# A change to a kernel

A Trainium2 kernel in raw Bass. Each change is traced through the code before it is run; then its result is given, and at the end why.

## The inputs

The reference program's inputs, by name, type and shape:

~~~text
x: float32 [4, 512, 512]
cond_2048: float32 [4, 512]
L0_attn_wq: float32 [512, 512]
L0_attn_wk: float32 [128, 512]
L0_attn_wv: float32 [128, 512]
L0_attn_wo: float32 [512, 512]
L0_cond2_W_ih: float32 [512, 1536]
L0_cond2_W_hh: float32 [512, 1536]
L0_cond2_b_ih: float32 [1536]
L0_cond2_b_hh: float32 [1536]
L0_ffn_gate_w: float32 [16, 512]
L0_ffn_w1: bfloat16 [16, 352, 512]
L0_ffn_w2: bfloat16 [16, 512, 352]
L0_ffn_w3: bfloat16 [16, 352, 512]
L0_ffn_sw1: bfloat16 [704, 512]
L0_ffn_sw2: bfloat16 [512, 704]
L0_ffn_sw3: bfloat16 [704, 512]
~~~

## The kernel

This version passes the check below. Parts that the changes do not touch are left out, as marked.

~~~python
from contextlib import ExitStack
import concourse.bass as bass
from concourse import mybir
P = 128
B, S, D = 4, 512, 512
NKV, G, HD = 8, 4, 16
E, TOPI, SI = 16, 352, 704
KT = D // P
ST = S // P
QT = NKV * G // 4
M3 = 3 * D // P
TB = 64
NBLK = S // TB
TOK = B * TB
ROWS = E * TOPI + SI
NCH = -(-ROWS // P)
PAIRS = TB // 2
SHARED, LOW = 32, 64
HALF = 2.0 ** 15
QS = 2.0 ** -4
CREDIT = 1
COLS, HALFC = 32, 16
ALU = mybir.AluOpType
ACT = mybir.ActivationFunctionType
AX = mybir.AxisListType
F32 = mybir.dt.float32
F16 = mybir.dt.float16
BF16 = mybir.dt.bfloat16
def build(nc, a):
    with ExitStack() as ctx:
        def keep(name, shape, dt):
            return ctx.enter_context(nc.sbuf_tensor(name, shape, dt))
        ps = ctx.enter_context(nc.psum_tensor("ps", [P, 8, 512], F32))
        x2T = keep("x2T", [P, KT, B, S], F32)
        whh = keep("whh", [P, 2, KT, 3 * D], F16)
        bias = keep("bias", [P, 2, M3], F32)
        gi_dram = nc.dram_tensor("gi_scratch", (NBLK, P, M3, B, TB), F32, kind="Internal").ap()
        nc.disable_value_cache = True
        attention(nc, a, ps, x2T, whh, bias, gi_dram)
        scan_and_ffn(nc, a, ps, x2T, whh, bias, gi_dram)
def attention(nc, a, ps, x2T, whh, bias, gi_dram):
    with ExitStack() as ctx:
        def sb(name, shape, dt):
            return ctx.enter_context(nc.sbuf_tensor(name, shape, dt))
        def sem(name):
            return ctx.enter_context(nc.semaphore(name))
        stage = sb("stage", [P, M3 * D], F32)
        wih = sb("wih", [P, 2, M3, KT, P], F16)
        sgq = sb("sgq", [P, KT, QT, P], F16)
        sgk = sb("sgk", [P, KT, 2, P], F16)
        sgv = sb("sgv", [P, KT, P], F16)
        sgo = sb("sgo", [P, QT, D], F16)
        sums = sb("sums", [P, 4], F32)
        wsc = sb("wsc", [P, 4], F32)
        cs = sb("cs", [P, 2], F32)
        ones = sb("ones", [P, P], F32)
        negI = sb("negI", [P, P], F16)
        mask = sb("mask", [P, 2, P], F16)
        sel = sb("sel", [P, 32, P], F16)
        cst = sb("cst", [P, 8], F32)
        xT = sb("xT", [P, KT, S], F32)
        grid = sb("grid", [P, D], F32)
        dist = sb("dist", [P, KT, D], F32)
        pairs = sb("pairs", [P, 2, 2, KT, S], F16)
        pairW, pairU = pairs[:, 0], pairs[:, 1]
        pairO = pairs[:].rearrange("p a s k t -> p (a s k t)").rearrange("p (s k t) -> p s k t", s=2, k=QT)
        pairX = sb("pairX", [P, 2, KT, S], F16)
        kq = sb("kq", [P, 2, 2, S], F16)
        qd = sb("qd", [P, 2, S], F16)
        qq = sb("qq", [P, QT, S], F16)
        va = sb("va", [P, ST, NKV, 2 * HD], F32)
        mx = sb("mx", [P, ST, QT * 4], F32)
        nm = sb("nm", [P, ST, QT * 4], F16)
        nmT = sb("nmT", [P, S], F16)
        ident = sb("ident", [P, P], F16)
        prob = sb("prob", [P, 3, 2, S], F32)
        den, rec, on = dist[:, 0], dist[:, 1], dist[:, 2:4]
        gis = stage
        w_in, w_cast, w_sign, w_free = sem("w_in"), sem("w_cast"), sem("w_sign"), sem("w_free")
        summed, total = sem("summed"), sem("total")
        grid_done, passed = sem("grid_done"), sem("passed")
        const_in, x_in, ready, ones_set = sem("const_in"), sem("x_in"), sem("ready"), sem("ones_set")
        dve_step, hat_abs, hat_done, hat_hi, hat_lo = (
            sem("dve_step"), sem("hat_abs"), sem("hat_done"), sem("hat_hi"), sem("hat_lo"))
        x_hi, x_lo = sem("x_hi"), sem("x_lo")
        job_done = sem("job_done")
        hi_done, lo_done = sem("hi_done"), sem("lo_done")
# ... lines 88 to 94 left out
        JOBS = G0 + M3
        LOWS = KT + 2 + QT
        GROUPS = QT * ST * 2
# ... lines 98 to 100 left out
        def job_bank(n):
            return ps[:, 4 + n % 2, :]
# ... lines 103 to 142 left out
        def _(act):
# ... lines 144 to 151 left out
            for n, (w, sg, size) in enumerate(pieces):
                act.wait_ge(w_in, 16 * (n + 3))
                flat = sg[:].rearrange("p a b c -> p (a b c)") if len(sg.shape) == 4 else sg[:].rearrange("p a b -> p (a b)")
                nc.scalar.activation(flat, stage[:, 0:size], ACT.Sign).then_inc(w_sign, 1)
            with act.Fori(0, B) as b:
# ... lines 157 to 198 left out
        def _(dve):
# ... lines 200 to 209 left out
            for n, (w, sg, size) in enumerate(pieces):
                dve.wait_ge(w_sign, n + 1)
                nc.vector.tensor_reduce(sums[:, n:n + 1], stage[:, 0:size], AX.X, ALU.add,
                                        apply_absolute_value=True).then_inc(w_free, 1)
            dve.wait_ge(w_free, 6)
            nc.vector.tensor_copy(wsc[:], sums[:]).then_inc(summed, 1)
# ... lines 216 to 219 left out
            def link(ins):
                setup[0] += 1
                ins.then_inc(dve_step, 1)
                dve.wait_ge(dve_step, setup[0])
            for n, count in enumerate((2 * D * D, 2 * P * D, P * D, D * D)):
                link(nc.vector.tensor_scalar(wsc[:, n:n + 1], ps[:, 7, n:n + 1], 1.0 / count, 1e-5, ALU.mult, ALU.max))
            link(nc.vector.tensor_tensor(cs[:, 0:1], wsc[:, 0:1], wsc[:, 1:2], ALU.mult))
            link(nc.vector.tensor_scalar(cs[:, 0:1], cs[:, 0:1], HD ** -0.5 / (QS * QS), None, ALU.mult))
            link(nc.vector.tensor_tensor(cs[:, 1:2], wsc[:, 2:3], wsc[:, 3:4], ALU.mult))
            nc.vector.tensor_copy(wsc[:, 0:2], cs[:]).then_inc(ready, 1)
            FIRST = setup[0]
            STEPS = 2 + 2 * QT
            with dve.Fori(0, B) as b:
                done = [0]
                def step(ins):
                    done[0] += 1
                    ins.then_inc(dve_step, 1)
                    dve.wait_ge(dve_step, b * STEPS + FIRST + done[0])
                dve.wait_ge(x_in, b * 32 + 32)
                step(nc.vector.tensor_scalar(grid[:], grid[:], 1.0, 0.5, ALU.add, ALU.mult))
                step(nc.vector.tensor_scalar(grid[:], grid[:], float(D - 1), 0.0, ALU.mult, ALU.max))
                nc.vector.tensor_scalar(grid[:], grid[:], float(D - 1), None, ALU.min).then_inc(grid_done, 1)
                dve.wait_ge(x_hi, b + 1)
                nc.vector.tensor_tensor(pairX[:, 1], xT[:], pairX[:, 0], ALU.subtract).then_inc(x_lo, 1)
                dve.wait_ge(hat_hi, b + 1)
                nc.vector.tensor_tensor(pairW[:, 1], dist[:], pairW[:, 0], ALU.subtract).then_inc(hat_lo, 1)
                for n in range(LOWS):
                    job = n if n < KT + 2 else n + 2
                    dve.wait_ge(hi_done, b * LOWS + n + 1)
                    dve.wait_ge(job_done, b * JOBS + job + 1 + CREDIT)
                    if n < KT:
                        last = nc.vector.tensor_tensor(pairU[:, 1, n], job_bank(job), pairU[:, 0, n], ALU.subtract)
                    elif n < KT + 2:
                        last = nc.vector.scalar_tensor_tensor(out=kq[:, 1, n - KT], in0=job_bank(job), scalar=QS,
                                                              in1=kq[:, 0, n - KT], op0=ALU.mult, op1=ALU.subtract)
                    else:
                        q = n - KT - 2
                        last = nc.vector.scalar_tensor_tensor(out=qq[:, q], in0=job_bank(job), scalar=QS,
                                                              in1=qd[:, q % 2], op0=ALU.mult, op1=ALU.add)
                    last.then_inc(lo_done, 1)
                for g in range(GROUPS):
# ... lines 261 to 266 left out
                dve.wait_ge(max_done, (b + 1) * GROUPS)
                nc.vector.tensor_scalar(nm[:], mx[:], -1.0, None, ALU.mult).then_inc(nm_done, 1)
                dve.wait_ge(nm_turned, b + 1)
                nc.vector.tensor_copy(nmT[0:32, :], ps[0:32, 6, 0:S // 2].bitcast(F16)).then_inc(nmT_done, 1)
                for t in range(QT):
# ... lines 272 to 276 left out
                    if t >= 2:
                        dve.wait_ge(o_lo, b * QT + t - 1)
                    nc.vector.tensor_tensor(on[:, t % 2], po, rec, ALU.mult).then_inc(on_done, 1)
                    dve.wait_ge(on_done, b * QT + t + 1 + CREDIT)
                for n in range(KT):
                    dve.wait_ge(job_done, b * JOBS + O0 + n + 1 + CREDIT)
                    nc.vector.scalar_tensor_tensor(out=x2T[:, n, bass.ds(b, 1), :].rearrange("p o s -> p (o s)"),
                                                   in0=job_bank(O0 + n), scalar=cs[:, 1:2], in1=xT[:, n],
                                                   op0=ALU.mult, op1=ALU.add).then_inc(x2_done, 1)
                for n in range(KT):
                    dve.wait_ge(x2_hi, b * KT + n + 1)
# ... lines 288 to 291 left out
        def _(pe):
            pe.sem_inc(job_done, CREDIT)
            pe.wait_ge(summed, 1)
            pe.wait_ge(ones_set, 1)
            pe.matmul(ps[:, 7, 0:4], ones[:], wsc[:], start=True, stop=True).then_inc(total, 1)
            pe.wait_ge(ready, 4)
            pe.wait_ge(const_in, 6 * 16)
            with pe.Fori(0, B) as b:
                def open_job(n):
# ... lines 301 to 309 left out
                    elif last < G0:
                        pe.wait_ge(x2_done, b * KT + last - O0 + 1 + CREDIT)
                    else:
                        pe.wait_ge(gi_done, b * M3 + last - G0 + 1 + CREDIT)
                def product(out, pairs, last_sem=None):
                    for i, (l, r) in enumerate(pairs):
                        mm = pe.matmul(out, l, r, start=(i == 0), stop=(i == len(pairs) - 1))
                    return mm
# ... lines 318 to 327 left out
                for n in range(2):
                    open_job(V0 + n)
                    for t in range(2):
                        at = (2 * n + t) * P
                        for k in range(KT):
                            for u in range(2):
                                mm = pe.matmul(job_bank(V0 + n)[:, t * P:(t + 1) * P], pairU[:, u, k, at:at + P], sgv[:, k],
                                               start=(t + k + u == 0), stop=(k == KT - 1 and u == 1), skip_group_check=True)
                    mm.then_inc(job_done, 1)
                for n in range(QT):
# ... lines 338 to 340 left out
                for g in range(GROUPS):
# ... lines 342 to 344 left out
                    if g >= 2:
                        pe.wait_ge(max_done, b * GROUPS + g - 1)
                    else:
                        pe.wait_ge(exp_done, b * GROUPS + CREDIT)
                    at = slice(st * P, (st + 1) * P)
                    for jj in range(2):
                        pe.matmul(ps[:, set_ + jj, at], negI[:], mask[:, 0], start=True, stop=False, skip_group_check=True)
                    for kk in range(2):
                        for jj in range(2):
                            r = slice(32 * (2 * (g % 2) + jj), 32 * (2 * (g % 2) + jj) + 32)
                            mm = pe.matmul(ps[:, set_ + jj, 0:(st + 1) * P], qq[r, tile, at], kq[r, kk, half, 0:(st + 1) * P],
                                           start=False, stop=(kk == 1), skip_group_check=True)
                    mm.then_inc(s_full, 1)
                pe.wait_ge(nm_done, b + 1)
# ... lines 359 to 362 left out
                def heads_out(g):
# ... lines 364 to 366 left out
                    if g % (2 * ST) == 0:
                        if tile >= 2:
                            pe.wait_ge(on_done, b * QT + tile - 1 + CREDIT)
                        else:
                            pe.wait_ge(on_done, b * QT + CREDIT)
                    for jj in range(2):
                        j = 2 * (g % 2) + jj
                        mm = pe.matmul(ps[32 * j:32 * j + 32, 6 + tile % 2, tt * P:S], va[:, tt, 4 * half + j],
                                       prob[:, g % 3, jj, tt * P:S], start=(tt == 0), stop=(tt == ST - 1), skip_group_check=True)
                    mm.then_inc(pv_done, 1)
                for g in range(GROUPS):
# ... lines 378 to 383 left out
                    for jj in range(2):
                        h = 4 * tile + 2 * (g % 2) + jj
                        pe.matmul(ps[:, set_ + jj, at], negI[:], mask[:, 1], start=True, stop=False, skip_group_check=True)
                        pe.matmul(ps[:, set_ + jj, tt * P:S], sel[:, h], nmT[:, tt * P:S], start=False, stop=False,
                                  skip_group_check=True)
                    for kk in range(2):
                        for jj in range(2):
                            r = slice(32 * (2 * (g % 2) + jj), 32 * (2 * (g % 2) + jj) + 32)
                            mm = pe.matmul(ps[:, set_ + jj, tt * P:S], kq[r, kk, half, at], qq[r, tile, tt * P:S],
                                           start=False, stop=(kk == 1), skip_group_check=True)
                    mm.then_inc(s_full, 1)
                    if g >= 1:
# ... lines 396 to 406 left out
def scan_and_ffn(nc, a, ps, x2T, whh, bias, gi_dram):
    with ExitStack() as ctx:
        def sb(name, shape, dt):
            return ctx.enter_context(nc.sbuf_tensor(name, shape, dt))
        def sem(name):
            return ctx.enter_context(nc.semaphore(name))
# ... lines 413 to 433 left out
        sg = sb("sg", [P, 2, TOK], F32)
        up1 = sb("up1", [P, TOK], F32)
        up2 = sb("up2", [P, TOK], F32)
        hidf = sb("hidf", [P, TOK], F32)
        hid = sb("hid", [P, 2, TOK], F16)
        xo = sb("xo", [P, KT, B, TB], F32)
# ... lines 440 to 442 left out
        identf = sb("identf", [P, P], F32)
        zero = sb("zero", [P, 512], F16)
        logit = sb("logit", [P, 2, E], F32)
        score = sb("score", [P, 2, E], F32)
# ... lines 447 to 455 left out
        h_ready, r_done, z_done, n_done = sem("h_ready"), sem("r_done"), sem("z_done"), sem("n_done")
        r_turned, z_turned, n_turned, n_scaled = sem("r_turned"), sem("z_turned"), sem("n_turned"), sem("n_scaled")
# ... lines 458 to 461 left out
        wsb_done = sem("wsb_done")
        sg_done, gated, hidf_done, hid_hi, hid_lo, hid_zero = (
            sem("sg_done"), sem("gated"), sem("hidf_done"), sem("hid_hi"), sem("hid_lo"), sem("hid_zero"))
        hf_ready, logit_done, logit_ready, scored, rstep = (
            sem("hf_ready"), sem("logit_done"), sem("logit_ready"), sem("scored"), sem("rstep"))
# ... lines 467 to 469 left out
        RB, ZB, NB, WB, YB, LB = 0, 1, 2, 4, 5, 7
        UB = (3, LB)
        hi, lo = hcur[:, :, 0:B], hcur[:, :, HALFC:HALFC + B]
        def parts_of(tile):
            return tile.rearrange("p k (s c) -> p k c s", c=HALFC)[:, :, 0:B]
        DOWNS = NCH + 1
        NINIT = 5
        FIRST_UP = 1
        GATED0 = 3
        GI_HALF = TB // 2
        LEAD, LAST = 2, PAIRS - 1
        MID = PAIRS // 2 - 1
        CEND = LEAD + NCH // 2
# ... lines 483 to 490 left out
            def gi_half(blk, half):
                t = slice(half * GI_HALF, (half + 1) * GI_HALF)
                sp.dma_start(gi[:, :, :, t], gi_dram[bass.ds(blk, 1), :, :, :, t].rearrange("o p m b t -> p (o m) b t")).then_inc(gi_in[half], 16)
            def w13_load(f, k, u):
                sp.wait_ge(up_done, f * NCH + k + CREDIT)
                sp.dma_start(w13[:, u], a["w13"][bass.ds(k, 1)].rearrange("o p (w k i) -> p (o w) k i", w=2, k=KT)).then_inc(w13_in[u], 16)
            def w2_load(f, k, u):
                sp.wait_ge(down_done, f * DOWNS + k + CREDIT)
                sp.dma_start(w2[:, u], a["w2"][bass.ds(k, 1)].rearrange("o p d -> p (o d)")).then_inc(w2_in[u], 16)
            def chunks(f):
                w13_load(f, 0, 0)
                with sp.Fori(0, NCH // 2 - 1) as i:
                    w13_load(f, 2 * i + 1, 1)
                    w2_load(f, 2 * i, 0)
                    w13_load(f, 2 * i + 2, 0)
                    w2_load(f, 2 * i + 1, 1)
                w13_load(f, NCH - 1, 1)
                w2_load(f, NCH - 2, 0)
                w2_load(f, NCH - 1, 1)
# ... lines 510 to 525 left out
        def _(pool):
# ... lines 527 to 531 left out
            nc.gpsimd.memset(w2[:], 0.0).then_inc(init, 1)
            nc.gpsimd.memset(zero[:], 0.0).then_inc(init, 1)
            pool.wait_ge(h_zero, 2)
            def gates(t, u):
                nc.gpsimd.tensor_copy(turn[:, u, :, :, 3 * HALFC:3 * HALFC + B].rearrange("p g k b -> p (g k) b"),
                                      gi[:, :, :, bass.ds(t, 1)].rearrange("p m b t -> p m (b t)")).then_inc(gates_set, 1)
            def copy_states(g, t):
                pool.wait_ge(h_ready, g + 2)
                pool.sem_inc(passed, 1)
                nc.gpsimd.tensor_copy(hb[:, :, :, :, bass.ds(t, 1)].rearrange("p s k b t -> p k s (b t)"),
                                      hcur[:].rearrange("p k (s c) -> p k s c", c=HALFC)[:, :, :, 0:B]).then_inc(copied, 1)
            def low_half(c):
                pool.wait_ge(hid_hi, c + 1)
                nc.gpsimd.tensor_tensor(hid[:, 1], hidf[:], hid[:, 0], ALU.subtract).then_inc(hid_lo, 1)
            def steps(blk, i0, i1, chunk):
                with pool.Fori(i0, i1) as i:
                    for u in range(2):
                        gates(2 * i + u + 1, 1 - u)
                        copy_states(blk * TB + 2 * i + u, 2 * i + u)
                        if chunk:
                            low_half((blk - 1) * NCH + 2 * (i - LEAD) + u)
            def first_gates(blk):
                pool.wait_ge(gi_in[0], blk * 16 + 16)
                pool.wait_ge(n_ready, blk * TB)
                pool.sem_inc(passed, 1)
                gates(0, 0)
            def second_half(blk):
                pool.wait_ge(gi_in[1], blk * 16 + 16)
                pool.sem_inc(passed, 1)
            def last_pair(blk):
                gates(TB - 1, 1)
                copy_states(blk * TB + TB - 2, TB - 2)
                copy_states(blk * TB + TB - 1, TB - 1)
            def clear_hidden(f):
                pool.wait_ge(hf_ready, f + 1)
                pool.wait_ge(down_done, f * DOWNS + CREDIT)
                pool.sem_inc(passed, 1)
                nc.gpsimd.memset(hid[:], 0.0).then_inc(hid_zero, 1)
            pool.wait_ge(gi_in[0], 16)
            gates(0, 0)
            steps(0, 0, MID, False)
            second_half(0)
            steps(0, MID, LAST, False)
            last_pair(0)
            with pool.Fori(1, NBLK) as blk:
                first_gates(blk)
                clear_hidden(blk - 1)
                steps(blk, 0, LEAD, False)
                steps(blk, LEAD, MID, True)
                second_half(blk)
                steps(blk, MID, CEND, True)
                steps(blk, CEND, LAST, False)
                last_pair(blk)
            clear_hidden(NBLK - 1)
        @block.scalar
        def _(act):
            act.sem_inc(out_done, 16)
            act.sem_inc(wsb_done, CREDIT)
            act.wait_ge(init_in, 5 * 16)
            nc.scalar.activation(score[:], ne[:], ACT.Sigmoid).then_inc(init, 1)
            def gate(c, u):
                act.wait_ge(gated, 2 * c - 1 + GATED0)
                act.wait_ge(weighed, c + 1)
                nc.scalar.copy(wsb[:], ps[:, WB, 0:TOK]).then_inc(wsb_done, 1)
                act.wait_ge(up_done, c + 1 + FIRST_UP + CREDIT)
                nc.scalar.activation(sg[:, u], ps[:, UB[u], 0:TOK], ACT.Sigmoid).then_inc(sg_done, 1)
            def high_half(c, downs):
                act.wait_ge(down_done, downs + CREDIT)
                act.wait_ge(hidf_done, c + 1 + CREDIT)
                nc.scalar.copy(hid[:, 0], hidf[:]).then_inc(hid_hi, 1)
            def early(g, c=None, downs=None):
                act.wait_ge(ur_ready, g + 1)
                nc.scalar.activation(r[:], ur[:], ACT.Sigmoid).then_inc(r_ready, 1)
                if c is not None:
                    high_half(c, downs)
                act.wait_ge(uz_ready, g + 1)
                nc.scalar.activation(omz[:], uz[:], ACT.Sigmoid, scale=-1.0).then_inc(z_ready, 1)
                nc.scalar.activation(z[:], uz[:], ACT.Sigmoid).then_inc(z_ready, 1)
            def late(g):
                act.wait_ge(n_ready, g + 1)
                nc.scalar.activation(cand[:], npre[:], ACT.Tanh).then_inc(cand_ready, 1)
            def steps(blk, i0, i1, chunk):
                with act.Fori(i0, i1) as i:
                    for u in range(2):
                        g = blk * TB + 2 * i + u
                        k = 2 * (i - LEAD) + u
                        late(g)
                        if chunk:
                            gate((blk - 1) * NCH + k, u)
                            early(g + 1, (blk - 1) * NCH + k, (blk - 1) * DOWNS + k + 1)
                        else:
                            early(g + 1)
            def score_experts(f):
                act.wait_ge(logit_ready, f + 1)
                nc.scalar.activation(score[:], logit[:], ACT.Sigmoid).then_inc(scored, 1)
            def weights_high(f):
                act.wait_ge(turned, f + 1)
                nc.scalar.copy(dwT[0:E], ps[0:E, LB, 128:128 + TOK]).then_inc(dwT_hi, 1)
            def send(f):
                act.wait_ge(out_ready, f + 1 + CREDIT)
                act.dma_start(a["out"][bass.ds(f, 1)].rearrange("o p n -> p (o n)"),
                              xo[:].rearrange("p k b t -> p (k b t)")).then_inc(out_done, 16)
            early(0)
            steps(0, 0, LAST, False)
            late(TB - 2)
            early(TB - 1)
            late(TB - 1)
            with act.Fori(1, NBLK) as blk:
                g = blk * TB
                early(g)
                late(g)
                score_experts(blk - 1)
                early(g + 1)
                late(g + 1)
                early(g + 2)
                late(g + 2)
                weights_high(blk - 1)
                early(g + 3)
                late(g + 3)
                early(g + 4)
                steps(blk, LEAD, CEND, True)
                steps(blk, CEND, LAST, False)
                late(g + TB - 2)
                early(g + TB - 1)
                late(g + TB - 1)
                send(blk - 1)
            score_experts(NBLK - 1)
            weights_high(NBLK - 1)
            with act.Fori(0, NCH // 2) as i:
                for u in range(2):
                    gate((NBLK - 1) * NCH + 2 * i + u, u)
                    high_half((NBLK - 1) * NCH + 2 * i + u, (NBLK - 1) * DOWNS + 2 * i + u + 1)
            send(NBLK - 1)
        @block.vector
        def _(dve):
            dve.sem_inc(hidf_done, CREDIT)
            dve.sem_inc(gated, GATED0)
            dve.sem_inc(out_ready, CREDIT)
            dve.wait_ge(init_in, 5 * 16)
            dve.wait_ge(dwT_zero, 1)
            nc.vector.memset(dwT[SHARED:SHARED + 1], 1.0).then_inc(init, 1)
            nc.vector.tensor_copy(gw[:, :, 0], gwf[:]).then_inc(rstep, 1)
            dve.wait_ge(h_zero, 2)
            nc.vector.tensor_copy(hi, h[:]).then_inc(rstep, 1)
            nc.vector.tensor_copy(turn_n[:, :, 2 * HALFC:2 * HALFC + B],
                                  bias[:, 1, 2 * KT:M3].unsqueeze(2).to_broadcast([P, KT, B])).then_inc(rstep, 1)
            dve.wait_ge(rstep, 3)
            nc.vector.tensor_tensor(gw[:, :, 1], gwf[:], gw[:, :, 0], ALU.subtract).then_inc(init, 1)
            nc.vector.tensor_tensor(lo, h[:], hi, ALU.subtract).then_inc(h_ready, 1)
            RSTEPS = 10
            def products(c, u):
                dve.wait_ge(hidf_done, c + CREDIT)
                dve.wait_ge(wsb_done, c + 1 + CREDIT)
                dve.wait_ge(sg_done, c + 1)
                nc.vector.tensor_tensor(up2[:], ps[:, UB[u], TOK:2 * TOK], wsb[:], ALU.mult).then_inc(gated, 1)
                nc.vector.tensor_tensor(up1[:], ps[:, UB[u], 0:TOK], sg[:, u], ALU.mult).then_inc(gated, 1)
            def early(g, u, c=None, cu=0):
                if c is not None:
                    products(c, cu)
                    dve.wait_ge(hid_lo, c + CREDIT)
                    dve.wait_ge(gated, c * 2 + 2 + GATED0)
                dve.wait_ge(r_done, g + 1)
                nc.vector.transpose(turn[:, u, 0, :, 0:COLS], ps[:, RB, 0:P].rearrange("p (k c) -> p k c", c=COLS)).then_inc(r_turned, 1)
                dve.wait_ge(r_turned, g + 1)
                dve.wait_ge(gates_set, g + 1)
                nc.vector.tensor_reduce(ur[:], parts_of(turn[:, u, 0]), AX.X, ALU.add).then_inc(ur_ready, 1)
                if c is not None:
                    nc.vector.tensor_tensor(hidf[:], up1[:], up2[:], ALU.mult).then_inc(hidf_done, 1)
                dve.wait_ge(z_done, g + 1)
                nc.vector.transpose(turn[:, u, 1, :, 0:COLS], ps[:, ZB, 0:P].rearrange("p (k c) -> p k c", c=COLS)).then_inc(z_turned, 1)
                dve.wait_ge(z_turned, g + 1)
                nc.vector.tensor_reduce(uz[:], parts_of(turn[:, u, 1]), AX.X, ALU.add).then_inc(uz_ready, 1)
            def late(g, u):
                dve.wait_ge(n_done, g + 1)
                nc.vector.transpose(turn_n[:, :, 0:COLS], ps[:, NB, 0:P].rearrange("p (k c) -> p k c", c=COLS)).then_inc(n_turned, 1)
                dve.wait_ge(n_turned, g + 1)
                dve.wait_ge(r_ready, g + 1)
                nc.vector.tensor_tensor(parts_of(turn[:, u, 2])[:, :, :, 0:3], parts_of(turn_n[:])[:, :, :, 0:3],
                                        r[:].unsqueeze(3).to_broadcast([P, KT, B, 3]), ALU.mult).then_inc(n_scaled, 1)
                dve.wait_ge(n_scaled, g + 1)
                nc.vector.tensor_reduce(npre[:], parts_of(turn[:, u, 2]), AX.X, ALU.add).then_inc(n_ready, 1)
                dve.wait_ge(copied, g + CREDIT)
                dve.wait_ge(z_ready, 2 * g + 2)
                nc.vector.tensor_tensor(zh[:], z[:], h[:], ALU.mult).then_inc(kept, 1)
                dve.wait_ge(kept, g + 1)
                dve.wait_ge(cand_ready, g + 1)
                nc.vector.tensor_tensor(fresh[:], cand[:], omz[:], ALU.mult).then_inc(fresh_done, 1)
                dve.wait_ge(fresh_done, g * 3 + 1)
                nc.vector.tensor_tensor(hi, fresh[:], zh[:], ALU.add).then_inc(fresh_done, 1)
                nc.vector.tensor_tensor(h[:], fresh[:], zh[:], ALU.add).then_inc(fresh_done, 1)
                dve.wait_ge(fresh_done, g * 3 + 3)
                nc.vector.tensor_tensor(lo, h[:], hi, ALU.subtract).then_inc(h_ready, 1)
            def gate_chunk(c, u):
                products(c, u)
                dve.wait_ge(hid_lo, c + CREDIT)
                dve.wait_ge(gated, c * 2 + 2 + GATED0)
                nc.vector.tensor_tensor(hidf[:], up1[:], up2[:], ALU.mult).then_inc(hidf_done, 1)
                dve.wait_ge(hid_hi, c + 1)
                nc.vector.tensor_tensor(hid[:, 1], hidf[:], hid[:, 0], ALU.subtract).then_inc(hid_lo, 1)
            def take_states(f):
                dve.wait_ge(copied, (f + 1) * TB + CREDIT)
                dve.wait_ge(up_done, f * NCH + FIRST_UP + CREDIT)
                nc.vector.tensor_copy(hf[:].rearrange("p s k t -> p (s k t)"), hb[:].rearrange("p s k b t -> p (s k b t)")).then_inc(hf_ready, 1)
            def take_logits(f):
                dve.wait_ge(logit_done, f + 1)
                nc.vector.tensor_reduce(logit[:], ps[:, LB, 0:4 * E].rearrange("p (t s e) -> p t e s", t=2, s=2), AX.X,
                                        ALU.add).then_inc(logit_ready, 1)
            def pick(f, n):
                done = [5 * n]
                def step(ins):
                    done[0] += 1
                    ins.then_inc(rstep, 1)
                    dve.wait_ge(rstep, f * RSTEPS + 3 + done[0])
                source = score if n == 0 else left
                step(nc.vector.tensor_reduce(best[:, n], source[:], AX.X, ALU.max))
                step(nc.vector.tensor_tensor(tie[:], source[:], best[:, n].unsqueeze(2).to_broadcast([P, 2, E]), ALU.is_equal))
                step(nc.vector.tensor_tensor(tie[:], tie[:], ne[:], ALU.mult))
                step(nc.vector.tensor_reduce(first[:], tie[:], AX.X, ALU.min))
                step(nc.vector.tensor_tensor(hit[:, n], tie[:], first[:].unsqueeze(2).to_broadcast([P, 2, E]), ALU.is_equal))
            def route_tokens(f):
                dve.wait_ge(scored, f + 1)
                pick(f, 0)
                nc.vector.scalar_tensor_tensor(out=left[:], in0=hit[:, 0], scalar=-4.0, in1=score[:],
                                               op0=ALU.mult, op1=ALU.add).then_inc(rtail, 1)
                dve.wait_ge(rtail, f * 5 + 1)
                pick(f, 1)
                nc.vector.tensor_tensor(hit[:, 0], hit[:, 0], hit[:, 1], ALU.add).then_inc(rtail, 1)
                nc.vector.tensor_tensor(best[:, 0], best[:, 0], best[:, 1], ALU.add).then_inc(rtail, 1)
                dve.wait_ge(rtail, f * 5 + 3)
                nc.vector.reciprocal(first[:], best[:, 0]).then_inc(rtail, 1)
                nc.vector.tensor_tensor(route[:], hit[:, 0], score[:], ALU.mult).then_inc(rtail, 1)
                dve.wait_ge(rtail, f * 5 + 5)
                nc.vector.tensor_tensor(left[:], route[:], first[:].unsqueeze(2).to_broadcast([P, 2, E]), ALU.mult).then_inc(routed, 1)
            def weights_low(f):
                dve.wait_ge(dwT_hi, f + 1)
                nc.vector.tensor_tensor(dwT[LOW:LOW + E], ps[0:E, LB, 128:128 + TOK], dwT[0:E], ALU.subtract).then_inc(dwT_lo, 1)
            def result(f):
                dve.wait_ge(down_done, (f + 1) * DOWNS + CREDIT)
                dve.wait_ge(out_done, f * 16 + 16)
                nc.vector.tensor_tensor(xo[:], ps[:, YB:YB + 2, :].rearrange("p y (k b t) -> p (y k) b t", k=2, b=B),
                                        x2T[:, :, :, bass.ds(f * TB, TB)], ALU.add).then_inc(out_ready, 1)
            def steps(blk, i0, i1, chunk):
                with dve.Fori(i0, i1) as i:
                    for u in range(2):
                        late(blk * TB + 2 * i + u, u)
                        early(blk * TB + 2 * i + u + 1, 1 - u,
                              (blk - 1) * NCH + 2 * (i - LEAD) + u if chunk else None, u)
            early(0, 0)
            steps(0, 0, LAST, False)
            late(TB - 2, 0)
            early(TB - 1, 1)
            late(TB - 1, 1)
            with dve.Fori(1, NBLK) as blk:
                g = blk * TB
                take_states(blk - 1)
                early(g, 0)
                late(g, 0)
                take_logits(blk - 1)
                early(g + 1, 1)
                late(g + 1, 1)
                route_tokens(blk - 1)
                early(g + 2, 0)
                late(g + 2, 0)
                weights_low(blk - 1)
                early(g + 3, 1)
                late(g + 3, 1)
                early(g + 4, 0)
                steps(blk, LEAD, CEND, True)
                steps(blk, CEND, LAST, False)
                late(g + TB - 2, 0)
                early(g + TB - 1, 1)
                result(blk - 1)
                late(g + TB - 1, 1)
            take_states(NBLK - 1)
            take_logits(NBLK - 1)
            route_tokens(NBLK - 1)
            weights_low(NBLK - 1)
            with dve.Fori(0, NCH // 2) as i:
                for u in range(2):
                    gate_chunk((NBLK - 1) * NCH + 2 * i + u, u)
            result(NBLK - 1)
        @block.tensor
        def _(pe):
            pe.wait_ge(init, NINIT)
            pe.wait_ge(init_in, 5 * 16)
            pe.sem_inc(up_done, CREDIT + FIRST_UP)
            pe.sem_inc(down_done, CREDIT)
            def scan_step(g):
                pe.wait_ge(h_ready, g + 1)
                for gate, (bank, done) in enumerate(((RB, r_done), (ZB, z_done), (NB, n_done))):
                    for k in range(KT):
                        for s in range(2):
                            for j in range(P // COLS):
                                at = gate * D + j * P
                                mm = pe.matmul(ps[j * COLS:(j + 1) * COLS, bank, 0:P], hcur[:, k], whh[:, s, k, at:at + P],
                                               start=(k + s == 0), stop=(k == KT - 1 and s == 1), skip_group_check=True)
                    mm.then_inc(done, 1)
            def up_opens(c, u, loads):
                pe.wait_ge(w13_in[u], loads * 16)
                pe.wait_ge(gated, 2 * c - 2 + GATED0)
                pe.wait_ge(wsb_done, c + CREDIT)
            def up(k, u):
                for w in range(2):
                    for kk in range(KT):
                        for s in range(2):
                            mm = pe.matmul(ps[:, UB[u], w * TOK:(w + 1) * TOK], w13[:, u, w, kk], hf[:, s, kk],
                                           start=(w + kk + s == 0), stop=(kk == KT - 1 and s == 1), skip_group_check=True)
                    if w == 0:
                        pe.matmul(ps[:, WB, 0:TOK], owner[:, bass.ds(k, 1)].rearrange("p o i -> p (o i)"), dwT[:],
                                  start=True, stop=True).then_inc(weighed, 1)
                mm.then_inc(up_done, 1)
            def down(c, slot, loads):
                pe.wait_ge(w2_in[slot], loads * 16 + 16)
                pe.wait_ge(hid_lo, c + CREDIT)
                for d in range(KT):
                    for s in range(2):
                        mm = pe.matmul(ps[:, YB + d // 2, (d % 2) * TOK:(d % 2 + 1) * TOK], w2[:, slot, d * P:(d + 1) * P],
                                       hid[:, s], start=False, stop=False, skip_group_check=True)
                mm.then_inc(down_done, 1)
            def logits(f):
                pe.wait_ge(hf_ready, f + 1)
                for t in range(2):
                    for k in range(KT):
                        for s in range(2):
                            mm = pe.matmul(ps[:, LB, t * 2 * E:(t + 1) * 2 * E], hf[:, s, k, t * P:(t + 1) * P],
                                           gw[:, k].rearrange("p s e -> p (s e)"), start=(t + k + s == 0),
                                           stop=(k == KT - 1 and s == 1), skip_group_check=True)
                mm.then_inc(logit_done, 1)
                pe.wait_ge(out_ready, f + CREDIT)
                for y in range(2):
                    pe.matmul(ps[:, YB + y, :], zero[:, 0:P], zero[:], start=True, stop=False, skip_group_check=True)
            def turn_weights(f):
                pe.wait_ge(routed, f + 1)
                for t in range(2):
                    mm = pe.transpose(ps[0:E, LB, (t + 1) * P:(t + 2) * P], left[:, t], identf[:])
                mm.then_inc(turned, 1)
            def start_chunks(f):
                pe.wait_ge(dwT_hi, f + 1)
                pe.wait_ge(dwT_lo, f + 1)
                pe.wait_ge(hid_zero, f + 1)
                pe.sem_inc(passed, 1)
            def steps(blk, i0, i1, chunk):
                with pe.Fori(i0, i1) as i:
                    for u in range(2):
                        c = (blk - 1) * NCH + 2 * (i - LEAD) + u
                        loads = (blk - 1) * (NCH // 2) + i - LEAD
                        if chunk:
                            up_opens(c, u, loads + 1)
                        scan_step(blk * TB + 2 * i + u)
                        if chunk:
                            up(2 * (i - LEAD) + u, u)
                            down(c, 1 - u, loads + u)
            steps(0, 0, PAIRS, False)
            with pe.Fori(1, NBLK) as blk:
                g = blk * TB
                scan_step(g)
                logits(blk - 1)
                scan_step(g + 1)
                scan_step(g + 2)
                turn_weights(blk - 1)
                scan_step(g + 3)
                start_chunks(blk - 1)
                steps(blk, LEAD, CEND, True)
                scan_step(g + 2 * CEND)
                down(blk * NCH, 1, blk * (NCH // 2))
                scan_step(g + 2 * CEND + 1)
                steps(blk, CEND + 1, PAIRS, False)
            f = NBLK - 1
            logits(f)
            turn_weights(f)
            start_chunks(f)
            with pe.Fori(0, NCH // 2) as i:
                for u in range(2):
                    loads = f * (NCH // 2) + i
                    up_opens(f * NCH + 2 * i + u, u, loads + 1)
                    up(2 * i + u, u)
                    down(f * NCH + 2 * i + u, 1 - u, loads + u)
            down(NBLK * NCH, 1, NBLK * (NCH // 2))
def kernel(x, cond_2048, L0_attn_wq, L0_attn_wk, L0_attn_wv, L0_attn_wo, L0_cond2_W_ih, L0_cond2_W_hh,
           L0_cond2_b_ih, L0_cond2_b_hh, L0_ffn_gate_w, L0_ffn_w1, L0_ffn_w2, L0_ffn_w3, L0_ffn_sw1,
           L0_ffn_sw2, L0_ffn_sw3):
    import numpy as np
    import concourse.bacc as bacc
    from concourse.bass_utils import run_bass_kernel_spmd
    unit = np.arange(D).reshape(P // COLS, KT, COLS).transpose(1, 0, 2).reshape(D)
    def rows(w):
        return w.reshape(-1, P, w.shape[-1]).transpose(1, 0, 2)
    wq = np.asarray(L0_attn_wq).reshape(2, 4, G, HD, D).transpose(4, 2, 0, 1, 3)
    wq = np.stack([wq, wq], axis=4).reshape(D, QT * P)
    wk = np.asarray(L0_attn_wk).reshape(2, 4, HD, D).transpose(3, 0, 1, 2)
    wk = np.stack([wk, wk], axis=3).reshape(D, 2 * P)
    wv = np.asarray(L0_attn_wv).T
    wo = np.asarray(L0_attn_wo).T.reshape(2, 4, G, HD, D).transpose(2, 0, 1, 3, 4)
    wo = np.stack([wo, np.zeros_like(wo)], axis=3).reshape(QT * P, D)
    def hidden(w, sw):
        flat = np.concatenate([np.asarray(w).reshape(E * TOPI, D), np.asarray(sw)])
        return np.concatenate([flat, np.zeros((NCH * P - ROWS, D), flat.dtype)])
    ups = [hidden(w, sw)[:, unit].reshape(NCH, P, KT, P).transpose(0, 3, 2, 1)
           for w, sw in ((L0_ffn_w1, L0_ffn_sw1), (L0_ffn_w3, L0_ffn_sw3))]
    w13 = np.stack(ups, axis=2).reshape(NCH, P, 2 * KT * P)
    w2 = hidden(np.asarray(L0_ffn_w2).transpose(0, 2, 1), np.asarray(L0_ffn_sw2).T).reshape(NCH, P, D)
    r = np.arange(P)
    owner = np.zeros((P, NCH * P), w13.dtype)
    for e in range(E):
        owner[e, e * TOPI:(e + 1) * TOPI] = 1
    owner[LOW:LOW + E] = owner[0:E]
    owner[SHARED, E * TOPI:ROWS] = 1
    sel = np.repeat(np.eye(P, 32, dtype=np.float16)[:, :, None], P, axis=2)
    cst = np.zeros((P, 8), np.float32)
    cst[:, 0:KT] = -(r[:, None] + P * np.arange(KT))
    cst[:, 4] = np.where(r % 32 >= HD, -QS, 0.0)
    arrays = {
        "xT": np.asarray(x).transpose(0, 2, 1),
        "cond": np.asarray(cond_2048),
        "h0": rows(np.asarray(cond_2048).T[unit]),
        "wq": rows(wq), "wk": rows(wk), "wv": rows(wv), "wo": rows(wo),
        "W_ih": rows(np.asarray(L0_cond2_W_ih).reshape(D, 3, D)[:, :, unit].reshape(D, 3 * D)),
        "W_hh": rows(np.asarray(L0_cond2_W_hh)[unit]),
        "bias": np.stack([np.asarray(v).reshape(3, D)[:, unit].reshape(M3, P).T for v in (L0_cond2_b_ih, L0_cond2_b_hh)], axis=1),
        "gate": rows(np.asarray(L0_ffn_gate_w).T[unit]),
        "w13": w13, "w2": w2, "owner": owner.reshape(P, NCH, P),
        "negI": (-HALF * np.eye(P)).astype(np.float16), "ident": np.eye(P, dtype=np.float16),
        "identf": np.eye(P, dtype=np.float32), "sel": sel, "cst": cst,
        "mask": np.stack([np.where(r[None, :] > r[:, None], HALF, 0.0), np.where(r[None, :] < r[:, None], HALF, 0.0)],
                         axis=1).astype(np.float16),
        "ne": np.broadcast_to(np.arange(E, dtype=np.float32) - 100, (P, 2, E)),
    }
    nc = bacc.Bacc("TRN2", target_bir_lowering=False, num_devices=1)
    a = {}
    for name, value in arrays.items():
        arrays[name] = value = np.ascontiguousarray(value)
        a[name] = nc.dram_tensor("in_" + name, value.shape, mybir.dt.from_np(value.dtype), kind="ExternalInput").ap()
    a["out"] = nc.dram_tensor("out", (NBLK, P, KT * B * TB), F32, kind="ExternalOutput").ap()
# ... lines 965 to 968 left out
~~~

## The check

Each version is built for the chip and then run in the instruction-level simulator with its race detector on. The run must end, and the outputs must be finite and agree with the reference within bounds. A version can fail by a data race, a semaphore race, a deadlock, NaN or inf, wrong values, a read of memory that it has not written, or a refusal by the build. The simulator fills memory that was never written with NaN and refuses most reads of bytes that still belong to an earlier tile.

## Change 1, to the kernel above

~~~diff
--- before.py
+++ after.py
@@ -20,6 +20,7 @@
 QS = 2.0 ** -4
 CREDIT = 1
 COLS, HALFC = 32, 16
+WARM = 10
 ALU = mybir.AluOpType
 ACT = mybir.ActivationFunctionType
 AX = mybir.AxisListType
@@ -600,10 +601,10 @@
                 act.wait_ge(hidf_done, c + 1 + CREDIT)
                 nc.scalar.copy(hid[:, 0], hidf[:]).then_inc(hid_hi, 1)
             def early(g, c=None, downs=None):
+                if c is not None:
+                    high_half(c, downs)
                 act.wait_ge(ur_ready, g + 1)
                 nc.scalar.activation(r[:], ur[:], ACT.Sigmoid).then_inc(r_ready, 1)
-                if c is not None:
-                    high_half(c, downs)
                 act.wait_ge(uz_ready, g + 1)
                 nc.scalar.activation(omz[:], uz[:], ACT.Sigmoid, scale=-1.0).then_inc(z_ready, 1)
                 nc.scalar.activation(z[:], uz[:], ACT.Sigmoid).then_inc(z_ready, 1)
@@ -690,13 +691,12 @@
                     products(c, cu)
                     dve.wait_ge(hid_lo, c + CREDIT)
                     dve.wait_ge(gated, c * 2 + 2 + GATED0)
+                    nc.vector.tensor_tensor(hidf[:], up1[:], up2[:], ALU.mult).then_inc(hidf_done, 1)
                 dve.wait_ge(r_done, g + 1)
                 nc.vector.transpose(turn[:, u, 0, :, 0:COLS], ps[:, RB, 0:P].rearrange("p (k c) -> p k c", c=COLS)).then_inc(r_turned, 1)
                 dve.wait_ge(r_turned, g + 1)
                 dve.wait_ge(gates_set, g + 1)
                 nc.vector.tensor_reduce(ur[:], parts_of(turn[:, u, 0]), AX.X, ALU.add).then_inc(ur_ready, 1)
-                if c is not None:
-                    nc.vector.tensor_tensor(hidf[:], up1[:], up2[:], ALU.mult).then_inc(hidf_done, 1)
                 dve.wait_ge(z_done, g + 1)
                 nc.vector.transpose(turn[:, u, 1, :, 0:COLS], ps[:, ZB, 0:P].rearrange("p (k c) -> p k c", c=COLS)).then_inc(z_turned, 1)
                 dve.wait_ge(z_turned, g + 1)
@@ -826,6 +826,9 @@
                                 mm = pe.matmul(ps[j * COLS:(j + 1) * COLS, bank, 0:P], hcur[:, k], whh[:, s, k, at:at + P],
                                                start=(k + s == 0), stop=(k == KT - 1 and s == 1), skip_group_check=True)
                     mm.then_inc(done, 1)
+            def warm():
+                for _ in range(WARM):
+                    pe.matmul(ps[:, RB, P:512], zero[:, 0:P], zero[:, 0:3 * P], start=True, stop=True, skip_group_check=True)
             def up_opens(c, u, loads):
                 pe.wait_ge(w13_in[u], loads * 16)
                 pe.wait_ge(gated, 2 * c - 2 + GATED0)
@@ -881,20 +884,25 @@
                         if chunk:
                             up(2 * (i - LEAD) + u, u)
                             down(c, 1 - u, loads + u)
+                        else:
+                            warm()
             steps(0, 0, PAIRS, False)
             with pe.Fori(1, NBLK) as blk:
                 g = blk * TB
                 scan_step(g)
                 logits(blk - 1)
                 scan_step(g + 1)
+                warm()
                 scan_step(g + 2)
                 turn_weights(blk - 1)
                 scan_step(g + 3)
+                warm()
                 start_chunks(blk - 1)
                 steps(blk, LEAD, CEND, True)
                 scan_step(g + 2 * CEND)
                 down(blk * NCH, 1, blk * (NCH // 2))
                 scan_step(g + 2 * CEND + 1)
+                warm()
                 steps(blk, CEND + 1, PAIRS, False)
             f = NBLK - 1
             logits(f)
~~~

### Trace

1. Hunks in order.
- `WARM = 10`: new constant.
- ScalarE `early`: `high_half(c, downs)` moves ahead of `wait_ge(ur_ready, g + 1)` and the `r` sigmoid. Touches `hidf`, `hid[:, 0]`, `down_done`, `hidf_done`, `hid_hi`.
- VectorE `early`: the `hidf` product moves ahead of `wait_ge(r_done, g + 1)` and the transpose out of bank `RB`. Touches `up1`, `up2`, `hidf`, `hidf_done`.
- New `warm()`: ten matmuls into `ps[:, RB, P:512]`, bank 0, from `zero`, `start=True`, with no wait and no increment.
- `warm()` is called after every chunkless `scan_step` in `steps` and after `scan_step(g + 1)`, `(g + 3)` and `(g + 2 * CEND + 1)`.

2. Operands of `warm`. `zero` is `[P, 512]` F16. The stationary operand is 128×128 and the moving one 128×384. The output spans columns 128 to 511, 384 fp32 values inside one bank, so the shapes are legal. `zero` is written by `nc.gpsimd.memset(zero[:], 0.0).then_inc(init, 1)`, and TensorE opens with `pe.wait_ge(init, NINIT)`. Four increments of `init` with printed targets besides this one exist (`w2` memset, `score`, `dwT`, `gw`), which makes 5 = `NINIT`. The read of `zero` is covered.

3. Written-bits. Does `start=True` in `warm` spoil an open sum in bank 0? It clears the bank's bits on all four quadrants but leaves the data. The `RB` group of step g was issued whole before it. The next `scan_step` opens each quadrant j with `start=(k + s == 0)`. Matmuls finish in program order, so no partial sum is open. Columns 0 to 127 keep their values.

4. Who reads bank 0 while `warm` writes it? Step g = 0, from `steps(0, 0, PAIRS, False)`:
- TensorE waits `h_ready >= 1`, issues 32 matmuls into `RB` and raises `r_done` to 1, then 32 into `ZB` (`z_done` = 1), then 32 into `NB` (`n_done` = 1), then `warm()`.
- VectorE `early(0, 0)` waits `r_done >= 1` and runs `nc.vector.transpose(turn[:, u, 0, :, 0:COLS], ps[:, RB, 0:P]...)`, raising `r_turned`.
- Does TensorE wait on anything that follows that transpose before `warm`? Its last wait was `h_ready >= 1`, met by the setup `tensor_tensor(lo, h[:], hi, ...)`, which precedes the transpose. `r_turned` is waited on only by VectorE.

So a TensorE write to columns 128:512 and a VectorE read of columns 0:128 touch bank 0, on all 128 partitions, with no semaphore between them. The Trainium skill, "PSUM — Partial Sum Buffer", states that two engines on one bank × quadrant collide even at disjoint columns, and that guarding goes by bank, not by address.

5. How is bank 0 guarded elsewhere? The next scan write waits `h_ready >= g + 2`, raised at the end of VectorE `late(g)`, after `wait_ge(r_turned, g + 1)`. That chain orders scan writes behind the transpose. `warm` is issued before that wait, so it stands outside the chain. The same holds at g = 63, the last trip of block 0, and at g = 65 and 67 in block 1. The 64 matmuls for `ZB` and `NB` often let the transpose finish first, yet that is timing only. At g = 65 VectorE runs `take_logits(0)` before `early(g + 1, 1)` and can arrive late. The pair is unordered on every schedule.

6. In the other direction, `warm` after step g against the transpose of step g + 1: that read waits `r_done >= g + 2`, raised by a matmul issued after `warm`. In-order completion closes this.

7. Moved `hidf` product. NCH = ⌈6336/128⌉ = 50, CEND = 27. For c = 0, `gated >= 5` = `GATED0` plus two products, so `up1` and `up2` are complete. The wait `hid_lo >= c + CREDIT` still stands above the write. It follows `low_half(c - 1)`, which waited on `hid_hi >= c`, so both readers of the old `hidf` are finished, given a credit on `hid_lo` that lies in lines left out. For c = 49, `gated >= 103` matches 3 + 100. No guard was lost.

8. Moved `high_half`: a cycle? For c = 0 (blk 1, i = 2, g = 68) it needs `hidf_done >= 2` and `down_done >= 2`. VectorE produces `hidf` after `late(68)` and `products(0)`, which need `cand_ready`, `wsb_done` and `sg_done`. ScalarE raises these in `late(g)` and `gate`, earlier in its queue. `down(0)` follows `up(0)` on TensorE and waits `hid_lo >= 1` and `w2_in`, neither of which depends on `r_ready` for step 69. `scan_step(69)` needs only `h_ready` from `late(68)`. Neither engine waits on something it has yet to issue, so the chain unwinds.

9. Weighing. The two moves keep their waits, the counts agree, and values in columns 0:128 are untouched. The one fault is `warm` writing bank `RB` with nothing ordering it against VectorE's transpose out of that bank, met first at g = 0. The byte ranges are disjoint, so the outcome depends on the detector judging PSUM by bank; the Trainium skill does not say how it does. The forecast is a data race, a PSUM bank conflict on bank 0.

Verdict before the run: it fails with a data race (chance of passing: 22 in 100).

### Result

The version failed with a data race.

~~~text
PsumBankConflict: PSUM bank conflict (core 0): PE WRITE(ps) and the earlier DVE READ(ps) both use PSUM bank 0, partitions 0-31, and nothing orders them: the earlier instruction is DVE instruction #491 and engine PE is only synchronized with DVE instructions through #490.
Prior Instruction I-6666 : DVE StreamTranspose wait:S[r_done]>=1 out=[dt.float32@turn_set:[[1536, 128], [64, 4], [1, 32]]] in=[dt.float32@ps_set:[[4096, 128], [1, 128]]]  update:S[r_turned]++1
Current Instruction I-8674 :  PE Matmult out=[dt.float32@ps_set+128:[[4096, 128], [1, 384]]] in=[dt.float16@zero_set:[[512, 128], [1, 384]], dt.float16@zero_set:[[512, 128], [1, 128]]] start_tensor_calc=True stop_tensor_calc=True tile_size=(128, 128) tile_position=(0, 0) 
~~~

## Trying a fix

Steps 4 and 5 found this: the unordered pair is `warm`'s Matmult into bank 0 and VectorE's StreamTranspose (#491) behind `r_done>=1`. TensorE is synchronized only through #490. `warm` must wait for its step's `r_turned`, at all four call sites; the readers of bank `RB` are those transposes.

~~~diff
--- before.py
+++ after.py
@@ -827,5 +827,6 @@
                                                start=(k + s == 0), stop=(k == KT - 1 and s == 1), skip_group_check=True)
                     mm.then_inc(done, 1)
-            def warm():
+            def warm(g):
+                pe.wait_ge(r_turned, g + 1)
                 for _ in range(WARM):
                     pe.matmul(ps[:, RB, P:512], zero[:, 0:P], zero[:, 0:3 * P], start=True, stop=True, skip_group_check=True)
@@ -886,5 +887,5 @@
                             down(c, 1 - u, loads + u)
                         else:
-                            warm()
+                            warm(blk * TB + 2 * i + u)
             steps(0, 0, PAIRS, False)
             with pe.Fori(1, NBLK) as blk:
@@ -893,9 +894,9 @@
                 logits(blk - 1)
                 scan_step(g + 1)
-                warm()
+                warm(g + 1)
                 scan_step(g + 2)
                 turn_weights(blk - 1)
                 scan_step(g + 3)
-                warm()
+                warm(g + 3)
                 start_chunks(blk - 1)
                 steps(blk, LEAD, CEND, True)
@@ -903,5 +904,5 @@
                 down(blk * NCH, 1, blk * (NCH // 2))
                 scan_step(g + 2 * CEND + 1)
-                warm()
+                warm(g + 2 * CEND + 1)
                 steps(blk, CEND + 1, PAIRS, False)
             f = NBLK - 1
~~~

The transpose of step g raises `r_turned` to g + 1, so each `warm` starts after it, and the next transpose waits for a later matmul. VectorE needs only work that TensorE issued earlier to reach that transpose, so no cycle forms. Each `r_turned` increment follows VectorE's own wait for the previous count, so the new wait brings no semaphore race. A second fault behind the moved `hidf` lines remains a small risk. Chance of passing: 91 in 100.

The patched version passed the check.

The run confirms that the `r_turned` wait orders the pair, and both moves passed along with it; neither was run alone, and nothing was run on a chip. The patch cures the fault and gives up the overlap of `warm` with that step's transpose. "VectorE needs only work that TensorE issued earlier" is false: it also waits for ScalarE (`cand_ready`) and the Pool engine (`gates_set`, `copied`). Those waits close no cycle.

## Why change 1 failed

The rule: two engines on one PSUM bank × quadrant need ordering even at disjoint columns; the Trainium skill, "PSUM — Partial Sum Buffer", states it. Before the change the `scan_step` writes kept it, since `h_ready >= g + 2` follows `wait_ge(r_turned, g + 1)`.

A chip is exposed too: by that page an overlap raises `PSUM_COLLISION` and mostly corrupts the read. Only the 64 `ZB` and `NB` matmuls separated the pair.

The trace in hindsight. Step 4 decided it: the same pair, bank and trip as the message.

Step 8 has one false word: "`scan_step(69)` needs only `h_ready`". It also stands behind `up_opens` for c = 1, which waits for `w13_in[1] >= 16`, `gated >= 3` and `wsb_done >= 2`. None of these closes a cycle.

The message settles the doubt of step 9: between two engines the detector judges PSUM by bank and partitions, not by bytes. The patched version keeps both moves, which agrees with steps 7 and 8.

Steps 7 and 8 rested on a `hid_lo` credit in left-out lines, and step 8 also on a `w2_in[1]` credit there, since the first printed load into that slot waits for `down_done >= 2`, which `down(0)` itself raises; step 2 assumed that no further `init` increment stands there.

To carry over. When matmuls are added into spare columns of a PSUM bank, list the other engines' accesses to that bank in the quadrants that the matmuls write. For each access find a semaphore chain that orders it before the matmuls, through a wait on TensorE ahead of them, or after them, through a wait on the other engine; disjoint columns give no protection.
